# A change to a kernel

A Trainium2 kernel in raw Bass. Each change is traced through the code before it is run; then its result is given, and at the end why.

## The inputs

From the reference program:

~~~python
kernel_name = 'mk_perceiver_d2_seqx_r4_a83f61'
~~~

The reference program's inputs, by name, type and shape:

~~~text
x: float32 [16, 64, 256]
ctx_1024: float32 [16, 1601, 256]
mask_B_ik0: int32 [16]
mask_Bx1xSxS2_fk0: float32 [16, 1, 64, 1601]
L0_xattn_Wq: float32 [256, 256]
L0_xattn_Wk: float32 [256, 256]
L0_xattn_Wv: float32 [256, 256]
L0_xattn_Wo: float32 [256, 256]
L0_attn_time_decay: float32 [256]
L0_attn_time_first: float32 [256]
L0_attn_Wk_t: float32 [256, 256]
L0_attn_Wv_t: float32 [256, 256]
L0_attn_Wr_t: float32 [256, 256]
L0_attn_Wk_c: float32 [1024, 256]
L0_attn_Wv_c: float32 [256, 1024]
L0_attn_Wr_c: float32 [256, 256]
L0_attn_ln1_g: float32 [256]
L0_attn_ln1_b: float32 [256]
L0_attn_ln2_g: float32 [256]
L0_attn_ln2_b: float32 [256]
L0_attn_mix_k: float32 [256]
L0_attn_mix_v: float32 [256]
L0_attn_mix_r: float32 [256]
L0_attn_cmix_k: float32 [256]
L0_attn_cmix_r: float32 [256]
L0_ffn_Wr: float32 [256, 8]
L0_ffn_W1: float32 [8, 256, 1024]
L0_ffn_b1: float32 [8, 1024]
L0_ffn_W2: float32 [8, 1024, 256]
L0_ffn_b2: float32 [8, 256]
L1_xattn_Wq: float32 [256, 256]
L1_xattn_bq: float32 [256]
L1_xattn_Wk: float32 [256, 256]
L1_xattn_bk: float32 [256]
L1_xattn_Wv: float32 [256, 256]
L1_xattn_bv: float32 [256]
L1_xattn_Wo: float32 [256, 256]
L1_xattn_bo: float32 [256]
L1_attn_Wq: float32 [256, 256]
L1_attn_Wk: float32 [256, 128]
L1_attn_Wv: float32 [256, 128]
L1_attn_Wo: float32 [256, 256]
L1_attn_lambda_q1: float32 [8]
L1_attn_lambda_k1: float32 [8]
L1_attn_lambda_q2: float32 [8]
L1_attn_lambda_k2: float32 [8]
L1_attn_rms_w: float32 [16]
L1_ffn_w_router: float32 [256]
L1_ffn_w_block: float32 [256, 256]
~~~

## The kernel

This version passes the check below. Parts that the changes do not touch are left out, as marked.

~~~python
from contextlib import ExitStack
import numpy as np
import concourse.bass as bass
from concourse import mybir
F32 = mybir.dt.float32
F32R = mybir.dt.float32r
ACT = mybir.ActivationFunctionType
ALU = mybir.AluOpType
AX = mybir.AxisListType
P = 128
NB, T, D, KEYS = 16, 64, 256, 1601
TOK = NB * T
NT = TOK // P
HALVES = D // P
BANK = 512
PAIRS = 8
PW = 32
KT = (KEYS + P - 1) // P
KPAD = KEYS + 1
# ... lines 20 to 22 left out
def shape_constants():
    r = np.arange(P)
    parts = []
    def put(name, a):
# ... lines 27 to 29 left out
        CONST[name] = (sum(x.shape[1] for x in parts), a.shape[1])
        parts.append(full)
    put("ident", np.eye(P))
# ... lines 33 to 50 left out
    return np.concatenate(parts, axis=1)
# ... lines 52 to 65 left out
def counted(eng, sem):
    at = [0]
    def link(ins):
        at[0] += 1
        ins.then_inc(sem, 1)
        eng.wait_ge(sem, at[0])
# ... lines 72 to 86 left out
def norm_stage(nc, chip, x, y, yT, weights, products=None, affine=None, twice=False, tag=""):
    with ExitStack() as ctx:
        def sb(name, shape, dt=F32):
            return ctx.enter_context(nc.sbuf_tensor(name + tag, shape, dt))
# ... lines 91 to 126 left out
        def _(act):
# ... lines 128 to 132 left out
            for q in range(2):
                for h in range(HALVES):
                    act.wait_ge(turned, 2 * q + h + 1)
                    src = ps[2 * q + h][:, :]
                    if affine is None:
                        nc.scalar.activation(yT(h, q), src, ACT.Copy)
# ... lines 139 to 142 left out
        def _(pe):
            for q in range(2):
                for n in range(4 * q, 4 * q + 4):
                    pe.wait_ge(y_ready, n + 1)
                    for h in range(HALVES):
                        ins = nc.tensor.transpose(ps[2 * q + h][:, P * (n % 4):P * (n % 4) + P],
                                                  z[:, n, P * h:P * h + P], chip.ident)
# ... lines 150 to 153 left out
def query_stage(nc, chip, yT, wq, bq, scale, qT, wk, wv, split, tag):
    with ExitStack() as ctx:
# ... lines 156 to 159 left out
        def _(pe):
            for h in range(HALVES):
                for q in range(2):
                    for c in range(HALVES):
                        ins = nc.tensor.matmul(ps[2 * h + q][:, :], wq[:, c, P * h:P * h + P],
                                               yT[:, c, BANK * q:BANK * q + BANK], start=c == 0, stop=c == 1)
                    ins.then_inc(done, 1)
        @block.vector
        def _(dve):
            for h in range(HALVES):
                for q in range(2):
                    dve.wait_ge(done, 2 * h + q + 1)
                    nc.vector.tensor_scalar(qT[:, h, BANK * q:BANK * q + BANK], ps[2 * h + q][:, :],
                                            bq[:, h:h + 1], scale, ALU.add, ALU.mult)
        @block.gpsimd
        def _(pool):
            link = counted(pool, chain)
            for w, (hi, lo) in zip((wk, wv), split):
                link(nc.gpsimd.tensor_copy(hi[:, :, :], w[:, :, :]))
# ... lines 179 to 185 stand in the diff
        def sb(name, shape, dt=F32):
            return ctx.enter_context(nc.sbuf_tensor(name + tag, shape, dt))
        def sem(name):
            return chip.sem(name + tag)
        xh, xl = sb("ctx_hi", [P, HALVES, KPAD], F32R), sb("ctx_lo", [P, HALVES, KPAD], F32R)
        kh, kl = sb("k_hi", [P, KPAD], F32R), sb("k_lo", [P, KPAD], F32R)
        stack = [sb(f"k_stack{i}", [P, 4, KPAD], F32R) for i in range(2)]
        v = [sb(f"v{i}", [P, KT * PAIRS, VP]) for i in range(2)]
# ... lines 194 to 203 stand in the diff
            pick = sb("pick", [P, P], F32R)
        SC = [ctx.enter_context(nc.psum_tensor(f"scores{i}{tag}", [P, BANK], F32)) for i in range(3)]
        ST = [ctx.enter_context(nc.psum_tensor(f"scoresT{i}{tag}", [P, BANK], F32)) for i in range(2)]
        PJ = [ctx.enter_context(nc.psum_tensor(f"project{i}{tag}", [P, BANK], F32)) for i in range(2)]
        OUT = ctx.enter_context(nc.psum_tensor("values" + tag, [P, HALVES, P], F32))
        raw_in = [sem(f"raw_in{i}") for i in range(2)]
        ctx_hi_done, ctx_ready, waits_passed = sem("ctx_hi_done"), sem("ctx_ready"), sem("waits_passed")
        set_up, q_hi_done, q_split, q_ready = sem("set_up"), sem("q_hi_done"), sem("q_split"), sem("q_ready")
        q_in = sem("q_in")
        mask_in, mask_step, mask_ready = [sem(f"mask_in{i}") for i in range(2)], sem("mask_step"), sem("mask_ready")
        k_projected, v_projected, k_hi_done = sem("k_projected"), sem("v_projected"), sem("k_hi_done")
        project_free = [sem(f"project_free{i}") for i in range(2)]
        stacked = [sem("stacked_a"), sem("stacked_b")]
        scored, score_free, max_step, max_ready = sem("scored"), sem("score_free"), sem("max_step"), sem("max_ready")
        scoredT, exp_done, values_done, out_kept = sem("scoredT"), sem("exp_done"), sem("values_done"), sem("out_kept")
        out_step, sp_passed, dve_passed = sem("out_step"), sem("sp_passed"), sem("dve_passed")
        block = ctx.enter_context(nc.Block())
        K_SLOT = {1: 0, 3: 1, 7: 2, 11: 3}
# ... lines 222 to 234 left out
        def unit(m, par, half, kind, k):
            index = (FIRST if is_int(m, 0) else LATER).index((kind, k)) + 15 * par
            return index % 2, 15 * half + index // 2
        def score_unit(n, h, k):
            if is_int(n, 0) and h == 0:
                return 17 + k - 1
            return 36 * n + 18 * h + 16 + k
        def bodies(eng, body, tail):
            body(0, 0, 0)
            for n in range(1, NB):
                body(n, n % 2, n // 2)
            tail()
        def bodies_ahead(eng, body):
            body(0, 0, 0)
            for n in range(1, NB - 1):
                body(n, n % 2, n // 2)
        def ahead(n, k):
            return not (isinstance(n, int) and n + k >= NB)
        @block.sync
        def _(sp):
            def context(m, j):
                if not (is_int(m, 0) and j < 2):
                    sp.wait_ge(ctx_ready, 4 * m + j - 1)
                sp.dma_start(raw[j % 2][:, :, 0:width(j)],
                             ctxT[bass.ds(m, 1), :, BANK * j:BANK * j + width(j)].rearrange(
                                 "a (c p) k -> p (a c) k", p=P)).then_inc(raw_in[j % 2], 16)
            def queries(m):
                sp.wait_ge(q_split, m + 1)
                for a in range(3):
                    for j in range(4):
                        sp.dma_start(qc[PW * a:PW * a + PW, j::4, :],
                                     qhl[PW * j:PW * j + PW, a // 2, :, :].bitcast(F32)).then_inc(q_in, 16)
            def keys(m, par, half, h, piece):
                for k in (4 * h + 2 * piece, 4 * h + 2 * piece + 1):
                    bank, before = unit(m, par, half, "k", k)
                    sp.wait_ge(project_free[bank], before + 1)
# ... lines 271 to 273 left out
                cols = slice(CUT, KPAD) if piece else slice(0, CUT)
                for a in range(3):
                    for j in range(4):
                        sp.dma_start(stack[h][PW * a:PW * a + PW, j, cols].bitcast(F32),
                                     (kl if a == 1 else kh)[PW * j:PW * j + PW, cols].bitcast(F32)).then_inc(stacked[piece], 16)
            def masks(m, par, later):
                if later:
                    sp.wait_ge(score_free, score_unit(m - 2, 1, 0))
                for k in range(2):
                    sp.dma_start(mf[par][T * k:T * k + T, :],
                                 mask[bass.ds(m, 1), :, :].rearrange("a q k -> (a q) k")).then_inc(mask_in[par], 16)
            context(0, 0)
            context(0, 1)
            if masked:
# ... lines 288 to 295 left out
            if masked:
# ... lines 297 to 302 left out
            def body(n, par, half):
# ... lines 304 to 307 left out
                if ahead(n, 1):
                    keys(n + 1, 1 - par, half + par, 0, 0)
                    keys(n + 1, 1 - par, half + par, 0, 1)
                if ahead(n, 2):
                    if masked:
# ... lines 313 to 315 left out
                if ahead(n, 1):
                    keys(n + 1, 1 - par, half + par, 1, 0)
                    keys(n + 1, 1 - par, half + par, 1, 1)
            bodies_ahead(sp, body)
            sp.wait_ge(ctx_ready, 4 * NB)
# ... lines 321 to 323 left out
        def _(pool):
# ... lines 325 to 327 left out
            def context(m, reuse):
                for j in range(4):
                    w, cols = width(j), slice(BANK * j, BANK * j + width(j))
# ... lines 331 to 334 left out
                    nc.gpsimd.tensor_copy(xh[:, :, cols], raw[j % 2][:, :, 0:w]).then_inc(ctx_hi_done, 1)
                    passed(ctx_hi_done, 4 * m + j + 1)
                    nc.gpsimd.tensor_tensor(xl[:, :, cols], raw[j % 2][:, :, 0:w], xh[:, :, cols].bitcast(F32),
                                            ALU.subtract).then_inc(ctx_ready, 1)
            def split_queries(m):
                now = qT[:, :, bass.ds(T * m, T)]
# ... lines 341 to 354 left out
            def masks(m, par, half):
                passed(mask_in[par], 32 * half + 32)
# ... lines 357 to 363 left out
            nc.gpsimd.memset(xh[:, :, KEYS:KPAD].bitcast(F32), 0.0).then_inc(set_up, 1)
            nc.gpsimd.memset(xl[:, :, KEYS:KPAD].bitcast(F32), 0.0).then_inc(set_up, 1)
# ... lines 366 to 369 left out
            if masked:
                masks(0, 0, 0)
            context(1, True)
            def body(n, par, half):
# ... lines 374 to 376 left out
                if masked:
                    masks(n + 1, 1 - par, half + par)
# ... lines 379 to 382 left out
        def _(pe):
            def k_unit(m, par, half, k):
                chunk, h = k % 4, k // 4
                bank, before = unit(m, par, half, "k", k)
                pe.wait_ge(ctx_ready, 4 * m + chunk + 1)
                after(pe, project_free[bank], before)
                for c in range(HALVES):
                    cols, outs = slice(BANK * chunk, BANK * chunk + even(chunk)), slice(P * h, P * h + P)
                    ins = split_products(nc, PJ[bank][:, 0:even(chunk)], (wk[0][:, c, outs], wk[1][:, c, outs]),
                                         (xh[:, c, cols], xl[:, c, cols]), c == 0, c == 1)
                ins.then_inc(k_projected, 1)
            def v_unit(m, par, half, u):
                bank, before = unit(m, par, half, "v", u)
                pe.wait_ge(ctx_ready, 4 * m + u // 2 + 1)
                after(pe, project_free[bank], before)
                for t in range(2 * u, min(2 * u + 2, KT)):
                    cols = slice(P * t, P * t + rows(t))
                    for c in range(HALVES):
                        ins = split_products(nc, PJ[bank][0:rows(t), D * (t % 2):D * (t % 2) + D],
                                             (xh[:, c, cols], xl[:, c, cols]),
                                             (wv[0][:, c, :], wv[1][:, c, :]), c == 0, c == 1)
                ins.then_inc(v_projected, 1)
            def score(m, par, h, k, bank, before):
                chunk, j = k // 4, k % 4
                cols = slice(BANK * chunk, BANK * chunk + even(chunk))
                if k == 0 and h == 0:
                    pe.wait_ge(q_ready, m + 1)
                if k in (0, 8):
                    pe.wait_ge(stacked[k // 8], 192 * (2 * m + h) + 192)
                after(pe, score_free, before - 2)
                nc.tensor.matmul(SC[bank][:, 0:even(chunk)], qs[par][0:96, 4 * h + j, :], stack[h][0:96, j, cols],
                                 start=True, stop=True).then_inc(scored, 1)
# ... lines 415 to 427 stand in the diff
                bank, cols = (h + t) % 2, slice(P * t, P * t + rows(t))
                if t == 0:
                    pe.wait_ge(score_free, score_unit(n, h, 0) if not is_int(n, 0) or h else 17)
                    if masked and h == 0:
                        pe.wait_ge(mask_ready, n + 1)
                after(pe, exp_done, at - 1)
                if masked:
                    nc.tensor.matmul(ST[bank][0:r, :], mb[par][:, cols], pick[:, :].rearrange("p (a c) -> p a c", a=1).to_broadcast([P, 4, P]),
                                     start=True, stop=False, skip_group_check=True)
                for j in range(4):
                    ins = nc.tensor.matmul(ST[bank][0:r, P * j:P * j + P], stack[h][:, j, cols],
                                           qs[par][:, 4 * h + j, :], start=not masked, stop=True,
                                           skip_group_check=masked)
# ... lines 441 to 447 stand in the diff
                    bank, before = unit(n, par, half, "v", t // 2)
                    pe.wait_ge(project_free[bank], before + 1)
                pe.wait_ge(exp_done, at + 1)
                for a in range(2):
                    for j in range(4):
                        ins = nc.tensor.matmul(OUT[PW * j:PW * j + PW, h, T * a:T * a + T],
                                               v[par][0:r, PAIRS * t + 4 * h + j, 16 * a:16 * a + PW],
# ... lines 455 to 461 stand in the diff
                v_unit(0, 0, 0, u)
            for k in range(4, 8):
                k_unit(0, 0, 0, k)
            for k in range(16):
                score(0, 0, 0, k, k % 3, k)
            turn_max(0, 1, 16)
            def group(n, par, half, h):
                last_batch, last = is_int(n, NB - 1), is_int(n, NB - 1) and h == 1
                first = is_int(n, 0) and h == 0
                nm, npar, nh = (n, par, 1) if h == 0 else (n + 1, 1 - par, 0)
                for t in range(KT):
                    if t == 0 and h:
                        values(n, par, half, 0, KT - 1)
                    elif t == 0 and not first:
                        values(n - 1, 1 - par, half + par - 1, 1, KT - 1)
                    scoresT(n, par, h, t)
# ... lines 478 to 484 stand in the diff
                        v_unit(n + 1, 1 - par, half + par, V_SLOT[h][t])
# ... lines 486 to 499 stand in the diff
            def k_hi(m, par, half, k):
                chunk, h = k % 4, k // 4
                bank, _ = unit(m, par, half, "k", k)
                cols = slice(BANK * chunk, BANK * chunk + even(chunk))
                act.wait_ge(k_projected, 8 * m + k + 1)
                if chunk in (0, 2) and not (is_int(m, 0) and h == 0):
                    act.wait_ge(stacked[chunk // 2], 192 * (2 * m + h))
                nc.scalar.activation(kh[:, cols], PJ[bank][:, 0:even(chunk)], ACT.Identity,
                                     bias=bk[:, h:h + 1]).then_inc(k_hi_done, 1)
            def v_copy(m, par, half, u):
                bank, _ = unit(m, par, half, "v", u)
                tiles, r = min(2, KT - 2 * u), rows(2 * u)
                act.wait_ge(v_projected, 7 * m + u + 1)
                if u == 0 and not (isinstance(m, int) and m < 2):
                    act.wait_ge(values_done, 26 * m - 26)
                pairs = v[par][0:r, 2 * PAIRS * u:2 * PAIRS * u + PAIRS * tiles, :].rearrange("p i (a c) -> p i a c", c=16)
                nc.scalar.activation(pairs[:, :, 0::2, :],
                                     PJ[bank][0:r, 0:D * tiles].rearrange("p (i a c) -> p i a c", a=2, c=16),
                                     ACT.Copy).then_inc(project_free[bank], 1)
            def exp(n, par, h, t):
# ... lines 520 to 531 stand in the diff
                v_copy(0, 0, 0, u)
            for k in range(4, 8):
                k_hi(0, 0, 0, k)
            def body(n, par, half):
                last_batch = is_int(n, NB - 1)
                for h in range(HALVES):
                    for t in range(KT):
                        exp(n, par, h, t)
                        if t == 0 and not (is_int(n, 0) and h == 0):
                            keep_out(2 * n + h - 1, 1 - h)
                        if t in K_SLOT and not last_batch:
                            k_hi(n + 1, 1 - par, half + par, 4 * h + K_SLOT[t])
                        if t in V_SLOT[h] and not last_batch:
                            v_copy(n + 1, 1 - par, half + par, V_SLOT[h][t])
            bodies(act, body, lambda: keep_out(2 * NB - 1, 1))
        @block.vector
        def _(dve):
            def k_lo(m, par, half, k):
                chunk, h = k % 4, k // 4
                bank, _ = unit(m, par, half, "k", k)
                cols = slice(BANK * chunk, BANK * chunk + even(chunk))
                dve.wait_ge(k_hi_done, 8 * m + k + 1)
                nc.vector.scalar_tensor_tensor(kl[:, cols], PJ[bank][:, 0:even(chunk)], bk[:, h:h + 1],
                                               kh[:, cols].bitcast(F32), ALU.add,
                                               ALU.subtract).then_inc(project_free[bank], 1)
            def largest(par, k, bank, before):
                chunk, j = k // 4, k % 4
                dve.wait_ge(scored, before + 1)
                w = width(chunk)
                if masked:
                    dve.sem_inc(dve_passed, 1)
                    nc.vector.tensor_tensor_reduce(
                        SC[bank][:, 0:w], SC[bank][:, 0:w], mf[par][:, BANK * chunk:BANK * chunk + w], 1.0, NEG,
                        ALU.add, ALU.max, parts[:, j, chunk:chunk + 1]).then_inc(score_free, 1)
# ... lines 566 to 578 stand in the diff
                nc.vector.tensor_tensor(
                    qs[par][96:P, 4 * h:4 * h + 4, :],
                    SC[bank][96:P, 0:P].rearrange("p (j c) -> p j c", j=1).to_broadcast([PW, 4, P]),
                    chip.cst("max_rows")[96:P, :].rearrange("p (j c) -> p j c", c=1).to_broadcast([PW, 4, P]),
                    ALU.mult).then_inc(score_free, 1)
# ... lines 584 to 605 stand in the diff
                k_lo(0, 0, 0, k)
            if masked:
                dve.wait_ge(mask_step, 1)
            for k in range(16):
                largest(0, k, k % 3, k)
            negate(0, 16)
            place_max(0, 0, 1, 16)
            def body(n, par, half):
                for h in range(HALVES):
                    last_batch, last = is_int(n, NB - 1), is_int(n, NB - 1) and h == 1
                    first = is_int(n, 0) and h == 0
                    nm, npar, nh = (n, par, 1) if h == 0 else (n + 1, 1 - par, 0)
                    for t in range(KT):
                        if t in K_SLOT and not last_batch:
                            k_lo(n + 1, 1 - par, half + par, 4 * h + K_SLOT[t])
                        if t == 2 and not first:
                            pn, ph = (n, 0) if h else (n - 1, 1)
                            finish(pn, ph, 2 * n + h - 1, 1, score_unit(n, h, 0))
                        if t == 2 and h == 1 and masked and not last:
                            dve.wait_ge(mask_step, 2 * n + 3)
                        if t in S_SLOT and not last:
                            for k in S_SLOT[t]:
                                largest(npar, k, (2 + k) % 3, score_unit(n, h, 1 + k))
                        if t == KT - 1 and not last:
                            negate(2 * n + h + 1, score_unit(n, h, 17))
                            place_max(npar, nh, 0, score_unit(n, h, 17))
            bodies(dve, body, lambda: finish(NB - 1, 1, 2 * NB - 1, 2, score_unit(NB - 1, 1, 1)))
def output_stage(nc, chip, attnT, wo, bo_row, late_in, loads, tag):
    with ExitStack() as ctx:
# ... lines 635 to 639 left out
        def _(pe):
# ... lines 641 to 643 left out
            for n in range(NT):
                out = ps[n // 2][:, D * (n % 2):D * (n % 2) + D]
                for c in range(HALVES):
                    ins = nc.tensor.matmul(out, attnT[:, c, P * n:P * n + P], wo[:, c, :], start=c == 0,
# ... lines 648 to 660 left out
def rwkv_stage(nc, chip, dram, tag):
    F = 4 * D
    FC = F // P
    with ExitStack() as ctx:
        def sb(name, shape, dt=F32):
            return ctx.enter_context(nc.sbuf_tensor(name + tag, shape, dt))
        y, shifted = sb("y", [P, NT, D]), sb("shifted", [P, HALVES, NB, T + 1])
        cols = {n: sb(n, [P, HALVES]) for n in ("ln1_g", "ln1_b", "ln2_g", "ln2_b", "time_first")}
# ... lines 669 to 675 left out
        weights = [(t[:, :], dram["L0_attn_" + n]) for n, t in cols.items()]
# ... lines 677 to 680 left out
        def target(h, q):
            return shifted[:, h, NB // 2 * q:NB // 2 * q + NB // 2, 1:T + 1]
        norm_stage(nc, chip, chip.x, y, target, weights, affine=(cols["ln1_g"], cols["ln1_b"]), twice=True, tag=tag)
        time_mix(nc, chip, y, shifted, mixes, cols["time_first"], wt, tag)
        with nc.sbuf_tensor("z2" + tag, [P, NT, D], F32) as z:
            norm_stage(nc, chip, y, z, target, [], affine=(cols["ln2_g"], cols["ln2_b"]), tag=tag + "2")
        channel_mix(nc, chip, y, shifted, mixes, wt["Wr_c"], wkc, wvc, tag)
def mix_tokens(nc, eng, link, shifted, mixes, rest, i, mixed, part):
    for h in range(HALVES):
        now, before = shifted[:, h, :, 1:T + 1], shifted[:, h, :, 0:T]
        view = mixed[:, h, :].rearrange("p (b t) -> p b t", t=T)
        link(nc.vector.tensor_scalar(part[:, :, :], before, rest[:, i, h:h + 1], None, ALU.mult))
        link(nc.vector.scalar_tensor_tensor(view, now, mixes[:, i, h:h + 1], part[:, :, :], ALU.mult, ALU.add))
def time_mix(nc, chip, y, shifted, mixes, first, wt, tag):
    EPS = 1e-8
    with ExitStack() as ctx:
        def sb(name, shape, dt=F32):
            return ctx.enter_context(nc.sbuf_tensor(name + tag, shape, dt))
# ... lines 699 to 701 left out
        mixed, part = [sb(f"mixed{i}", [P, HALVES, TOK]) for i in range(3)], sb("part", [P, NB, T])
# ... lines 703 to 705 left out
        pp = sb("pp", [P, NB, T + 1])
        p2, a, b, aa, e1, e2 = [sb(n, [P, TOK]) for n in ("p2", "a", "b", "aa", "e1", "e2")]
        ps = [ctx.enter_context(nc.psum_tensor(f"tm{i}{tag}", [P, BANK], F32)) for i in range(8)]
        chain, mixed_ready, projected, kept = sem("chain"), sem("mixed_ready"), sem("projected"), sem("kept")
# ... lines 710 to 717 left out
        def _(dve):
# ... lines 719 to 723 left out
            nc.vector.tensor_copy(seq(restart[:, :]), chip.cst("restart").rearrange("p (o t) -> p o t", o=1)
                                  .to_broadcast([P, NB, T]))
            nc.vector.memset(pp[:, :, 0:1], NEG)
            link(nc.vector.memset(seq(gap[:, :])[:, :, 0:1], NEG))
            for h in range(HALVES):
                k, v, r = [t[:, h, :] for t in kvr]
                before = pp[:, :, 0:T]
                dve.wait_ge(kept, 2 * h + 2)
# ... lines 732 to 743 left out
                link(nc.vector.tensor_tensor(seq(p2[:, :]), before, seq(k), ALU.max))
                nc.vector.tensor_tensor(seq(a[:, :]), before, seq(p2[:, :]), ALU.subtract).then_inc(a_in, 1)
                nc.vector.tensor_tensor(b[:, :], k, p2[:, :], ALU.subtract).then_inc(b_in, 1)
                dve.wait_ge(b_in, h + 1)
                link(nc.vector.scalar_tensor_tensor(seq(p2[:, :]), seq(k), first[:, h:h + 1], before,
                                                    ALU.add, ALU.max))
                nc.vector.tensor_tensor(seq(e1[:, :]), before, seq(p2[:, :]), ALU.subtract).then_inc(e1_in, 1)
                nc.vector.scalar_tensor_tensor(e2[:, :], k, first[:, h:h + 1], p2[:, :], ALU.add,
                                               ALU.subtract).then_inc(e2_in, 1)
                dve.wait_ge(kept, 4 + 2 * h + 2)
# ... lines 754 to 766 left out
                dve.wait_ge(kept, 8 + 2 * h + 2)
# ... lines 768 to 774 left out
        def _(pe):
            for i, n in enumerate(("Wk_t", "Wv_t", "Wr_t")):
                pe.wait_ge(mixed_ready, i + 1)
                for h in range(HALVES):
                    for q in range(2):
                        bank = 4 * (i % 2) + 2 * h + q
                        if i == 2:
                            pe.wait_ge(kept, 2 * h + q + 1)
                        for c in range(HALVES):
                            ins = nc.tensor.matmul(ps[bank][:, :], wt[n][:, c, P * h:P * h + P],
                                                   mixed[i][:, c, BANK * q:BANK * q + BANK], start=c == 0, stop=c == 1)
                        ins.then_inc(projected, 1)
            pe.wait_ge(kept, 12)
            for h in range(HALVES):
                pe.wait_ge(wkv_ready, h + 1)
                for n in range(NT):
                    ins = nc.tensor.transpose(ps[n // 2][:, D * (n % 2) + P * h:D * (n % 2) + P * h + P],
                                              kvr[2][:, h, P * n:P * n + P], chip.ident)
# ... lines 793 to 795 left out
        def _(act):
            for i in range(3):
                for h in range(HALVES):
                    for q in range(2):
                        act.wait_ge(projected, 4 * i + 2 * h + q + 1)
                        nc.scalar.activation(kvr[i][:, h, BANK * q:BANK * q + BANK],
                                             ps[4 * (i % 2) + 2 * h + q][:, :],
                                             ACT.Sigmoid if i == 2 else ACT.Copy).then_inc(kept, 1)
            for h in range(HALVES):
                for t, before, f, after in ((e, e_in, ACT.Exp, e_out), (gap, gap_in, ACT.Exp, gap_out),
# ... lines 806 to 808 left out
                    act.wait_ge(before, h + 1)
                    nc.scalar.activation(t[:, :], t[:, :], f).then_inc(after, 1)
def channel_mix(nc, chip, y, shifted, mixes, wrc, wkc, wvc, tag):
    FC = wvc.shape[1]
    with ExitStack() as ctx:
        def sb(name, shape, dt=F32):
            return ctx.enter_context(nc.sbuf_tensor(name + tag, shape, dt))
        def sem(name):
            return chip.sem(name + tag)
        rest, part = sb("crest", [P, 5, HALVES]), sb("cpart", [P, NB, T])
# ... lines 819 to 884 left out
def experts_stage(nc, chip, dram, tag):
# ... lines 886 to 888 left out
    with ExitStack() as ctx:
        def sb(name, shape, dt=F32):
            return ctx.enter_context(nc.sbuf_tensor(name + tag, shape, dt))
# ... lines 892 to 923 left out
        def _(sp):
            def body(e, par):
                after(sp, w1_ready, e)
                sp.dma_start(w1r[:, :, :], w1_d[bass.ds(e, 1), :, :].rearrange("a (c p) n -> p (a c) n", p=P)
                             ).then_inc(w1_in, 16)
                after(sp, gelu_done, 16 * (e - 1))
                sp.dma_start(b1[par][:, :], b1_d[bass.ds(e, 1), :, :].rearrange("a p f -> p (a f)")
                             ).then_inc(b1_in[par], 16)
                after(sp, w2_ready, e)
                sp.dma_start(w2r[:, :, :], w2_d[bass.ds(e, 1), :, :].rearrange("a (f p) n -> p (a f) n", p=P)
# ... lines 934 to 957 left out
        def _(pe):
            def up(e, par, part):
                pe.wait_ge(w1_ready, e + 1)
                for f in range(FC):
                    u = 16 * e + FC * part + f
                    after(pe, gelu_done, u - 3)
                    for c in range(HALVES):
                        cols, toks = slice(P * f, P * f + P), slice(BANK * part, BANK * part + BANK)
                        ins = split_products(nc, hid[f % 4][:, :], (w1[par][0][:, c, cols], w1[par][1][:, c, cols]),
                                             (yh[:, c, toks], yl[:, c, toks]), c == 0, c == 1)
                    ins.then_inc(hid_done, 1)
            def down(e, par, part):
                pe.wait_ge(w2_ready, e + 1)
                pe.wait_ge(g_ready, 16 * e + FC * part + FC)
                for t in range(4):
                    k = 2 * e + part
                    pe.wait_ge(added, 4 * k + t + 1)
                    for f in range(FC):
                        cols = slice(P * t, P * t + P)
                        ins = split_products(nc, out[t][:, D * part:D * part + D],
                                             (gh[part][:, f, cols], gl[part][:, f, cols]),
# ... lines 979 to 1001 left out
        def _(dve):
            dve.sem_inc(added, 4)
            def add(e, part):
                for t in range(4):
# ... lines 1006 to 1008 left out
                    nc.vector.scalar_tensor_tensor(tile, out[t][:, D * part:D * part + D],
                                                   gate[:, 4 * part + t, bass.ds(e, 1)], tile, ALU.mult,
# ... lines 1011 to 1026 left out
def route(nc, chip, yT, yh, yl, wr, gate, b2, tag):
    E = 8
    with ExitStack() as ctx:
        def sb(name, shape, dt=F32):
            return ctx.enter_context(nc.sbuf_tensor(name + tag, shape, dt))
# ... lines 1032 to 1050 left out
        def _(pe):
# ... lines 1052 to 1057 left out
            for n in range(NT):
                ins = nc.tensor.transpose(pt[n // 4][0:E, P * (n % 4):P * (n % 4) + P], gate[:, n, :], chip.ident)
# ... lines 1060 to 1070 left out
        def _(dve):
# ... lines 1072 to 1074 left out
            link(nc.vector.tensor_reduce(col[0][:, :], logits[:, :, :], AX.X, ALU.max))
            nc.vector.tensor_tensor(logits[:, :, :], logits[:, :, :], wide(col[0]), ALU.subtract).then_inc(shifted_l, 1)
            dve.wait_ge(exps, 1)
            link(nc.vector.tensor_reduce(col[0][:, :], logits[:, :, :], AX.X, ALU.max))
            link(nc.vector.tensor_reduce(col[1][:, :], logits[:, :, :], AX.X, ALU.add))
# ... lines 1080 to 1084 left out
            link(nc.vector.tensor_reduce(col[2][:, :], key[:, :, :], AX.X, ALU.max))
# ... lines 1086 to 1095 left out
def differential_stage(nc, chip, dram, tag):
    U, S, KV, HD = 16, T, 8, 8
    LAMBDA_INIT = 0.8 - 0.6 * float(np.exp(-0.3 * 12))
    with ExitStack() as ctx:
        def sb(name, shape, dt=F32):
            return ctx.enter_context(nc.sbuf_tensor(name + tag, shape, dt))
# ... lines 1102 to 1115 left out
        qT, kT, v = sb("qT", [P, 2, TOK]), sb("kT", [P, TOK]), sb("v", [P, NB, P])
        heads = sb("heads", [P, NB, P])
        unit_weight = sb("unit_weight", [P, U])
        with ExitStack() as c2:
            twice = c2.enter_context(nc.sbuf_tensor("twice" + tag, [P, HALVES, NB, 2, T], F32))
# ... lines 1121 to 1135 left out
            def _(pe):
                for i in range(3):
                    for q in range(2):
                        for sw in range(2):
                            bank = (4 * i + 2 * q + sw) % 8
# ... lines 1141 to 1143 left out
                            for c in range(HALVES):
                                ins = nc.tensor.matmul(pj[bank][:, :], w[:, c, :], yT[:, c, BANK * q:BANK * q + BANK],
# ... lines 1146 to 1148 left out
                for b in range(NB):
# ... lines 1150 to 1158 left out
            def _(dve):
# ... lines 1160 to 1162 left out
                nc.vector.tensor_reduce(ls[:, 0:2], lp[:, :, :], AX.X, ALU.add).then_inc(lam_in, 1)
                for i in range(3):
                    for q in range(2):
                        bank = (4 * i + 2 * q) % 8
                        dve.wait_ge(projected, 2 * i + q + 1)
                        after(dve, rotated, 2 * i + q)
                        for sw, table in enumerate(("cos", "sin")):
                            link(nc.vector.tensor_tensor(
                                rot[sw][:, :].rearrange("p (b t) -> p b t", t=T),
                                pj[bank + sw][:, :].rearrange("p (b t) -> p b t", t=T),
                                chip.cst(table).rearrange("p (o t) -> p o t", o=1).to_broadcast([P, NB // 2, T]),
# ... lines 1174 to 1184 left out
            def _(act):
                act.wait_ge(lam_in, 1)
                nc.scalar.activation(ls[:, 0:2], ls[:, 0:2], ACT.Exp).then_inc(lam_out, 1)
                for i in range(4):
                    act.wait_ge(v_done, i + 1)
                    nc.scalar.activation(v[:, 4 * i:4 * i + 4, :], pj[4 + i][:, :].rearrange("p (a c) -> p a c", c=P),
                                         ACT.Copy)
        causal_maps(nc, chip, qT, kT, v, heads, unit_weight, tag)
        ALL = NB * KV
        with ExitStack() as c3:
            sq = c3.enter_context(nc.sbuf_tensor("sq" + tag, [P, NB, P], F32))
# ... lines 1196 to 1203 left out
            def _(act):
# ... lines 1205 to 1207 left out
                for i in range(4):
                    act.wait_ge(turned, i + 1)
                    nc.scalar.activation(
                        qT[:, :, 4 * T * i:4 * T * i + 4 * T].rearrange("p r (b t) -> p b r t", t=T),
                        pt[i][:, :].rearrange("p (b r t) -> p b r t", r=2, t=T), ACT.Copy)
            @block.vector
            def _(dve):
# ... lines 1215 to 1217 left out
                link(nc.vector.tensor_reduce(ms[:, :], groups(sq), AX.X, ALU.add))
# ... lines 1219 to 1227 left out
            def _(pe):
                pe.wait_ge(normed, 1)
                for b in range(NB):
                    ins = nc.tensor.transpose(pt[b // 4][:, P * (b % 4):P * (b % 4) + P], heads[:, b, :], chip.ident)
# ... lines 1232 to 1234 left out
def causal_maps(nc, chip, qT, kT, v, heads, unit_weight, tag):
    U, KV, HD = 16, 8, 8
    with ExitStack() as ctx:
        def sb(name, shape, dt=F32):
            return ctx.enter_context(nc.sbuf_tensor(name + tag, shape, dt))
# ... lines 1240 to 1247 left out
        ps = [ctx.enter_context(nc.psum_tensor(f"ds{i}{tag}", [P, 2 * BANK], F32)) for i in range(2)]
        pt = [ctx.enter_context(nc.psum_tensor(f"dt{i}{tag}", [P, BANK], F32)) for i in range(2)]
        po = [ctx.enter_context(nc.psum_tensor(f"do{i}{tag}", [P, BANK], F32)) for i in range(2)]
        blocks_ready, scored, shifted, exp_done, waits_passed = (sem("blocks_ready"), sem("scored"), sem("shifted"),
                                                                 sem("exp_done"), sem("waits_passed"))
        taken, maxed, weight_step, diffed, turned, moved, valued, kept = [
            sem("m_" + n) for n in ("taken", "maxed", "weight_step", "diffed", "turned", "moved", "valued", "kept")]
# ... lines 1255 to 1257 left out
        def bodies(eng, body):
            body(0, 0)
            body(1, 1)
            with eng.Fori(1, NB // 2) as i:
# ... lines 1262 to 1266 left out
        def _(pool):
# ... lines 1268 to 1270 left out
            def body(b, par):
                if known(b, 2):
                    passed(scored, b - 1)
                nc.gpsimd.tensor_tensor(kb[par][:, :, :],
                                        kT[:, bass.ds(T * b, T)].rearrange("p (o t) -> p o t", o=1)
                                        .to_broadcast([P, U, T]), wide(chip.cst("unit_rows")), ALU.mult)
                nc.gpsimd.tensor_copy(qs[par][:, :].rearrange("p (r t) -> p r t", t=T), qT[:, :, bass.ds(T * b, T)])
                if known(b, 2):
                    passed(valued, b - 1)
                nc.gpsimd.tensor_tensor(vs[par][:, :], v[:, bass.ds(b, 1), :].rearrange("p o c -> p (o c)"),
# ... lines 1281 to 1286 left out
        def _(pe):
            def scores(b, par):
# ... lines 1289 to 1294 left out
                ins.then_inc(scored, 1)
            def values(b, par):
                pe.wait_ge(diffed, b + 1)
                for c in range(4):
                    ins = nc.tensor.transpose(pt[par][:, P * c:P * c + P],
                                              diff[par][:, 2 * c:2 * c + 2, :].rearrange("p k t -> p (k t)"),
                                              chip.ident)
                ins.then_inc(turned, 1)
                pe.wait_ge(moved, b + 1)
                after(pe, kept, b - 1)
                for c in range(4):
                    ins = nc.tensor.matmul(po[par][:, 4 * HD * c:4 * HD * c + 4 * HD], dT[par][:, c, :],
                                           vs[par][:, 4 * HD * c:4 * HD * c + 4 * HD], start=True, stop=True)
                ins.then_inc(valued, 1)
            def body(b, par):
                scores(b, par)
                if known(b, 1):
                    values(b - 1, 1 - par)
            bodies(pe, body)
            values(NB - 1, 1)
        @block.scalar
        def _(act):
            def move(b, par):
                act.wait_ge(turned, b + 1)
                nc.scalar.activation(dT[par][:, :, :], pt[par][:, :].rearrange("p (a c) -> p a c", c=P),
                                     ACT.Copy).then_inc(moved, 1)
# ... lines 1321 to 1326 left out
            move(NB - 1, 1)
        @block.vector
        def _(dve):
            def take(b, par):
                dve.wait_ge(scored, b + 1)
# ... lines 1332 to 1336 left out
                nc.vector.tensor_reduce(mx[:, par, :], sc[par][:, :, :], AX.X, ALU.max).then_inc(maxed, 1)
            def weigh(b, par):
# ... lines 1339 to 1342 left out
                step(nc.vector.tensor_reduce(sm[:, par, :], sc[par][:, :, :], AX.X, ALU.add), 1)
# ... lines 1344 to 1349 left out
            def keep(b, par):
                dve.wait_ge(valued, b + 1)
                nc.vector.tensor_scalar(heads[:, bass.ds(b, 1), :].rearrange("p o c -> p (o c)"), po[par][:, 0:P],
                                        1.0, None, ALU.mult).then_inc(kept, 1)
# ... lines 1354 to 1360 left out
            keep(NB - 2, 0)
            weigh(NB - 1, 1)
            keep(NB - 1, 1)
def depths_stage(nc, chip, dram, tag):
    KEPT = float(int(T * 0.75))
    with ExitStack() as ctx:
        def sb(name, shape, dt=F32):
            return ctx.enter_context(nc.sbuf_tensor(name + tag, shape, dt))
# ... lines 1369 to 1376 left out
        own, others, above, equal = [sb(n, [P, NT, T]) for n in ("own", "others", "above", "equal")]
# ... lines 1378 to 1387 left out
        def _(pe):
# ... lines 1389 to 1395 left out
            nc.tensor.matmul(pr[:, :], chip.cst("same_sequence"), own[:, :, :].rearrange("p n t -> p (n t)"),
# ... lines 1397 to 1404 left out
        def _(dve):
# ... lines 1406 to 1408 left out
            link(nc.vector.tensor_reduce(score[:, :], prod[:, :, :], AX.X, ALU.add))
            nc.vector.tensor_tensor(own[:, :, :], table("own_column"), wide(score, T), ALU.mult).then_inc(own_ready, 1)
            dve.wait_ge(spread, 1)
            link(nc.vector.tensor_copy(others[:, :, :], pr[:, :].rearrange("p (n t) -> p n t", t=T)))
            link(nc.vector.tensor_tensor(own[:, :, :], table("own_column"), others[:, :, :], ALU.mult))
            link(nc.vector.tensor_reduce(mine[:, :], own[:, :, :], AX.X, ALU.add))
# ... lines 1415 to 1418 left out
            link(nc.vector.tensor_reduce(rank[:, :], above[:, :, :], AX.X, ALU.add))
# ... lines 1420 to 1428 left out
def cross_stage(nc, chip, dram, layer, tag, mask):
    with ExitStack() as ctx:
        def sb(name, shape, dt=F32):
            return ctx.enter_context(nc.sbuf_tensor(name + tag, shape, dt))
        qT, raw = sb("qT", [P, HALVES, TOK]), [sb(f"raw{i}", [P, HALVES, BANK]) for i in range(2)]
        bq, bk, bv = sb("bq", [P, HALVES]), sb("bk", [P, HALVES]), sb("bv", [P, HALVES])
# ... lines 1435 to 1438 left out
        with ExitStack() as ctx2:
            split = [[ctx2.enter_context(nc.sbuf_tensor(n + tag, [P, HALVES, D], F32R))
                      for n in (w + "_hi", w + "_lo")] for w in ("wk", "wv")]
            with ExitStack() as ctx3:
# ... lines 1443 to 1447 left out
                if mask is not None:
                    weights += [(t[:, :], dram[layer + n]) for t, n in
                                ((bq, "bq"), (bk, "bk"), (bv, "bv"))]
                else:
                    zero_tiles(nc, [bq, bk, bv], tag)
                norm_stage(nc, chip, chip.x, y, lambda h, q: yT[:, h, BANK * q:BANK * q + BANK], weights, tag=tag)
                query_stage(nc, chip, yT, wq, bq, 1.0 if mask is None else 0.25, qT, wk, wv, split, tag)
            cross_attention(nc, chip, dram["ctxT"], qT, qT, *split, bk, bv, mask, raw, late, late_in, tag)
# ... lines 1456 to 1472 left out
def build(nc, dram, out):
    with ExitStack() as ctx:
        chip = Chip(nc)
        chip.x = ctx.enter_context(nc.sbuf_tensor("x", [P, NT, D], F32))
        chip.const = ctx.enter_context(nc.sbuf_tensor("const", list(CONSTANTS.shape), F32))
        chip.cst = lambda name: chip.const[:, CONST[name][0]:CONST[name][0] + CONST[name][1]]
        chip.ident = chip.cst("ident")
# ... lines 1480 to 1498 left out
COLUMNS = ["L0_attn_" + n for n in ("ln1_g", "ln1_b", "ln2_g", "ln2_b", "time_first", "mix_k", "mix_v", "mix_r",
                                     "cmix_k", "cmix_r")] + ["L1_xattn_" + n for n in ("bq", "bk", "bv")]
def laid_out(inputs):
    a = {k: np.asarray(v) for k, v in inputs.items()}
    o = {"x": a["x"].reshape(NT, P, D), "constants": CONSTANTS, "ctxT": a["ctx_1024"].transpose(0, 2, 1),
         "mask": a["mask_Bx1xSxS2_fk0"].reshape(NB, T, KEYS)}
# ... lines 1505 to 1521 left out
def kernel(**inputs):
# ... lines 1523 to 1530 left out
    return run_bass_kernel_spmd(nc, [{"in_" + k: v for k, v in arrays.items()}], core_ids=[0]).results[0]["out"].reshape(NB, T, D)
~~~

## The check

Each version is built for the chip and then run in the instruction-level simulator with its race detector on. The run must end, and the outputs must be finite and agree with the reference within bounds. A version can fail by a data race, a semaphore race, a deadlock, NaN or inf, wrong values, a read of memory that it has not written, or a refusal by the build. The simulator fills memory that was never written with NaN and refuses most reads of bytes that still belong to an earlier tile.

## Change 1, to the kernel above

~~~diff
--- before.py
+++ after.py
@@ -179,7 +179,7 @@
                 nc.gpsimd.tensor_tensor(lo[:, :, :], w[:, :, :], hi[:, :, :].bitcast(F32), ALU.subtract)
 def cross_attention(nc, chip, ctxT, qT, attnT, wk, wv, bk, bv, mask, raw, late, late_in, tag):
     masked = mask is not None
-    RING = 2
+    RING = 3
     CUT = 2 * BANK
     VP = 48
     with ExitStack() as ctx:
@@ -194,10 +194,9 @@
         eT = [sb(f"exp{i}", [P, BANK]) for i in range(RING)]
         qhl, qc = sb("q_hi_lo", [P, 2, HALVES, T], F32R), sb("q_rows", [P, PAIRS, T])
         qs = [sb(f"q_stack{i}", [P, PAIRS, P], F32R) for i in range(2)]
-        turn, eye = sb("neg_max_cols", [P, P], F32R), sb("eye", [P, P], F32R)
-        parts, neg = sb("max_parts", [P, 4, 4]), sb("neg_max", [P, 4])
-        kept = [sb(f"out_copy{i}", [P, P]) for i in range(2)]
-        rec, scaled, own0 = sb("rec", [P, P]), sb("scaled", [P, P]), sb("own0", [P, T])
+        turn = sb("neg_max_cols", [P, PW])
+        parts, high = sb("max_parts", [P, 4, 4]), sb("neg_max_hi", [P, 4], F32R)
+        kept, rec, own0 = sb("out_copy", [P, P]), sb("rec", [P, P]), sb("own0", [P, T])
         if masked:
             mf = [sb(f"mask_scaled{i}", [P, KEYS]) for i in range(2)]
             mb = [sb(f"mask_hi_lo{i}", [P, KPAD], F32R) for i in range(2)]
@@ -415,13 +414,13 @@
             def turn_max(group, bank, before):
                 pe.wait_ge(max_ready, group + 1)
                 after(pe, score_free, before - 2)
-                nc.tensor.matmul(SC[bank][:, 0:P], turn[:, :], eye[:, :], start=True, stop=True).then_inc(scored, 1)
-            def spread_sums(group, slot, bank, before):
+                nc.tensor.matmul(SC[bank][96:P, 0:P], turn[:, :], chip.ident, start=True, stop=True).then_inc(scored, 1)
+            def spread_sums(group, bank, before):
                 pe.wait_ge(out_kept, group + 1)
                 after(pe, score_free, before - 2)
                 for a in range(2):
                     ins = nc.tensor.matmul(SC[bank][:, T * a:T * a + T], chip.cst(f"sum_rows{a}"),
-                                           kept[slot][:, T * a:T * a + T], start=True, stop=True)
+                                           kept[:, T * a:T * a + T], start=True, stop=True)
                 ins.then_inc(scored, 1)
             def scoresT(n, par, h, t):
                 at, r = 26 * n + 13 * h + t, rows(t)
@@ -441,7 +440,7 @@
                 ins.then_inc(scoredT, 1)
             def values(n, par, half, h, t):
                 at, r = 26 * n + 13 * h + t, rows(t)
-                slot = (2 * par + h + t) % RING
+                slot = at % RING
                 if t == 0:
                     after(pe, out_kept, 2 * n + h)
                 if h == 0 and t % 2 == 0:
@@ -455,7 +454,7 @@
                                                eT[slot][0:r, P * j + T * a:P * j + T * a + T],
                                                start=t == 0 and a == 0, stop=t == KT - 1, skip_group_check=True)
                 ins.then_inc(values_done, 1)
-            pe.wait_ge(set_up, 9 if masked else 8)
+            pe.wait_ge(set_up, 8 if masked else 7)
             for k in range(4):
                 k_unit(0, 0, 0, k)
             for u in range(7):
@@ -478,7 +477,7 @@
                     if t in K_SLOT and not last_batch:
                         k_unit(n + 1, 1 - par, half + par, 4 * h + K_SLOT[t])
                     if t == 2 and not first:
-                        spread_sums(2 * n + h - 1, 1 - h, 1, score_unit(n, h, 0))
+                        spread_sums(2 * n + h - 1, 1, score_unit(n, h, 0))
                     if t == KT - 1 and not last:
                         turn_max(2 * n + h + 1, 0, score_unit(n, h, 17))
                     if t in V_SLOT[h] and not last_batch:
@@ -486,14 +485,15 @@
                     if t in S_SLOT and not last:
                         for k in S_SLOT[t]:
                             score(nm, npar, nh, k, (2 + k) % 3, score_unit(n, h, 1 + k))
-                    if t:
+                    if t and t % 2 == 0:
+                        values(n, par, half, h, t - 2)
                         values(n, par, half, h, t - 1)
             def body(n, par, half):
                 group(n, par, half, 0)
                 group(n, par, half, 1)
             def tail():
                 values(NB - 1, 1, NB // 2 - 1, 1, KT - 1)
-                spread_sums(2 * NB - 1, 1, 2, score_unit(NB - 1, 1, 1))
+                spread_sums(2 * NB - 1, 2, score_unit(NB - 1, 1, 1))
             bodies(pe, body, tail)
         @block.scalar
         def _(act):
@@ -520,12 +520,12 @@
                 at, r = 26 * n + 13 * h + t, rows(t)
                 act.wait_ge(scoredT, at + 1)
                 after(act, values_done, at - RING + 1)
-                nc.scalar.activation(eT[(2 * par + h + t) % RING][0:r, :], ST[(h + t) % 2][0:r, :],
+                nc.scalar.activation(eT[at % RING][0:r, :], ST[(h + t) % 2][0:r, :],
                                      ACT.Exp).then_inc(exp_done, 1)
             def keep_out(group, slot):
                 act.wait_ge(values_done, 13 * group + 13)
-                act.wait_ge(out_step, 3 * group + 1)
-                nc.scalar.activation(kept[slot][:, :], OUT[:, slot, :], ACT.Copy).then_inc(out_kept, 1)
+                act.wait_ge(out_step, 3 * group + 4)
+                nc.scalar.activation(kept[:, :], OUT[:, slot, :], ACT.Copy).then_inc(out_kept, 1)
             for k in range(4):
                 k_hi(0, 0, 0, k)
             for u in range(7):
@@ -566,13 +566,13 @@
                 else:
                     nc.vector.reduce_max(parts[:, j, chunk:chunk + 1], SC[bank][:, 0:w], AX.X).then_inc(score_free, 1)
             def negate(group, before):
-                cols = turn[:, 96:112].rearrange("p (j k) -> p j k", k=4)
+                cols = turn[:, 0:16].rearrange("p (j k) -> p j k", k=4)
                 dve.wait_ge(score_free, before)
-                nc.vector.tensor_reduce(neg[:, :], parts[:, :, :], AX.X, ALU.max, negate=True).then_inc(max_step, 1)
+                nc.vector.tensor_reduce(cols[:, :, 0], parts[:, :, :], AX.X, ALU.max, negate=True).then_inc(max_step, 1)
                 dve.wait_ge(max_step, 2 * group + 1)
-                nc.vector.tensor_copy(cols[:, :, 0], neg[:, :]).then_inc(max_step, 1)
+                nc.vector.tensor_copy(high[:, :], cols[:, :, 0]).then_inc(max_step, 1)
                 dve.wait_ge(max_step, 2 * group + 2)
-                nc.vector.tensor_tensor(cols[:, :, 1], neg[:, :], cols[:, :, 0].bitcast(F32),
+                nc.vector.tensor_tensor(cols[:, :, 1], cols[:, :, 0], high[:, :].bitcast(F32),
                                         ALU.subtract).then_inc(max_ready, 1)
             def place_max(par, h, bank, before):
                 dve.wait_ge(scored, before + 1)
@@ -584,22 +584,22 @@
             def finish(n, h, group, bank, before):
                 own = chip.cst("head_of_pair")
                 dve.wait_ge(scored, before + 1)
+                dve.wait_ge(out_step, 3 * group + 6)
                 nc.vector.reciprocal(rec[:, :], SC[bank][:, 0:P]).then_inc(score_free, 1)
                 dve.wait_ge(score_free, before + 1)
-                nc.vector.tensor_tensor(scaled[:, :], kept[h][:, :], rec[:, :], ALU.mult).then_inc(out_step, 1)
+                nc.vector.tensor_tensor(rec[:, :], kept[:, :], rec[:, :], ALU.mult).then_inc(out_step, 1)
                 dve.wait_ge(out_step, 3 * group + 7)
-                nc.vector.tensor_scalar(own0[:, :], scaled[:, 0:T], own[:, 0:1], bv[:, h:h + 1], ALU.mult,
+                nc.vector.tensor_scalar(own0[:, :], rec[:, 0:T], own[:, 0:1], bv[:, h:h + 1], ALU.mult,
                                         ALU.add).then_inc(out_step, 1)
                 dve.wait_ge(out_step, 3 * group + 8)
-                nc.vector.scalar_tensor_tensor(attnT[:, h, bass.ds(T * n, T)], scaled[:, T:P], own[:, 1:2], own0[:, :],
+                nc.vector.scalar_tensor_tensor(attnT[:, h, bass.ds(T * n, T)], rec[:, T:P], own[:, 1:2], own0[:, :],
                                                ALU.mult, ALU.add).then_inc(out_step, 1)
             dve.sem_inc(out_step, 6)
             for s in stack:
                 nc.vector.memset(s[96:P, :, :].bitcast(F32), 1.0).then_inc(set_up, 1)
             for s in v:
                 nc.vector.memset(s[:, :, 16:32], 1.0).then_inc(set_up, 1)
-            nc.vector.memset(turn[:, :].bitcast(F32), 0.0).then_inc(set_up, 1)
-            nc.vector.tensor_copy(eye[:, :], chip.ident).then_inc(set_up, 1)
+            nc.vector.memset(turn[:, :], 0.0).then_inc(set_up, 1)
             if masked:
                 nc.vector.tensor_copy(pick[:, :], chip.cst("same_query")).then_inc(set_up, 1)
             for k in range(8):
~~~

### Trace

1. The diff, hunk by hunk.
   - `RING` goes from 2 to 3: one more `eT` tile.
   - Tiles: `turn` becomes F32 `[P, PW]`; `eye`, `neg` and `scaled` go; `high` F32R `[P,4]` is new; `kept` becomes one tile.
   - `turn_max` writes `SC[bank][96:P, 0:P]` with `chip.ident`; `spread_sums` loses `slot`.
   - `values` takes `at % RING`.
   - PE waits for `set_up` 8 or 7.
   - The PE `group` loop runs `values` in pairs on even t.
   - `exp` uses `at % RING`; `keep_out` waits `3 * group + 4`.
   - `negate` writes `turn` and `high` directly.
   - `finish` gains a wait and works in `rec`.
   - The set-up drops `eye`.

2. The `eT` ring. Both sides index with `at = 26*n + 13*h + t`, and the printed `bodies` passes Python integers, so slots are plain numbers. For n=0, h=0 the slots are 0,1,2,0,... up to at=12 → 0; group 1 starts at 13 → 1. At the last, at=415 → 1. Can `exp` overwrite a slot still being read? `after(act, values_done, at - RING + 1)` asks for at−2, which is the count after values(at−3), the slot's previous user. For at=3 it asks for 1, for at=415 for 413. `values` waits `exp_done` at+1 before reading. The ring is closed on both sides.

3. Pairs of `values`. KT is 13, t runs 0..12. At t=2 values 0,1 run, at t=4 values 2,3, at t=12 values 10,11; value 12 runs at the next group's t=0, or in `tail`. Each runs once, in order, so `start=t == 0` and `stop=t == KT - 1` still bracket the group.

4. Does the delay lock PE and ACT? With a group's base B, scoresT(2) needs `exp_done` B+1. exp(0) needs `values_done` B−2, already met by the earlier group. At t=2 values(1) needs exp(1), which needs B−1, also met. scoresT(4) needs exp(2) done, which needs `values_done` B; value 12 of the previous group ran at t=0. At t=4 values(3) needs exp(3), which needs B+1, supplied at t=2. At t=12 values(11) needs exp(11), which needs B+9; values through 9 ran at t=10, giving B+10. With a ring of 2 exp(3) would have needed B+2, which t=2 also supplies. No cycle here.

5. Do ACT's other jobs close a cycle? After exp(t), `k_hi` and `v_copy` at slot t wait for PE's `k_unit` and `v_unit` of that t, issued before the pair at t. Even at odd t, exp(t) needs only value t−3, issued at t−1. `v_copy` with u=0 for m=n+1 waits `values_done` 26n, which value 12 of batch n−1, run at batch n's t=0, supplies. Nothing on ACT needs a value PE places behind it.

6. ST banks: `(h + t) % 2` has the parity of at, and scoresT waits `exp_done` at−1, the exp of at−2. Same bank, ordered.

7. One `kept`. `out_step` starts at 6; finish(g) brings 3g+7, 3g+8, 3g+9. The last reader of group g−1's `kept` is the multiply, which brings 3(g−1)+7 = 3g+4, exactly the new wait of `keep_out(g)`. PE's read for group g−1 comes earlier: finish waits on `scored` from that matmul first. For g=0 the wait of 4 is met by the 6; g=1 waits 7; g=31 waits 97 = finish(30)'s multiply. Does ACT wait on something behind itself? keep_out(g) stands in group g+1 at t=0, while finish(g−1) stands in DVE's group g at t=2. It is earlier work, so this closes too.

8. `rec` in place. The added `dve.wait_ge(out_step, 3 * group + 6)` equals finish(g−1)'s last increment, so earlier reads of `rec` and `own0` are complete before `reciprocal`. Next, the in-place multiply waits `score_free` before+1; both following reads wait 3g+7 or 3g+8. The Trainium skill says the DVE's drain does not make a same-engine read after write safe, and each such pair here has a semaphore wait. All increments of `out_step` come from DVE, in order, so ACT's wait cannot be met by a wrong one.

9. `negate`. The reduce writes `cols[:, :, 0]`, columns 0,4,8,12 of `turn`. Was PE's previous read finished? The previous `place_max` waited on `scored` of that matmul, and stands earlier on DVE. `high` and `cols[:, :, 1]` are covered by the same chain: `max_ready` → matmul → `scored`. Within the group, max_step 2g+1 orders the copy and 2g+2 the subtract; `max_ready` follows both. `neg`'s removal leaves no printed reader.

10. Is the value the same? Column 4j now holds the unrounded −max and 4j+1 holds −max − high. `place_max` multiplies by `max_rows` into `qs`, an F32R tile, so the write rounds row 96+4j to high and keeps the remainder in row 96+4j+1. The sum stays −max. Does this double count? It would if `qs` kept full F32, but it is declared `F32R`. A small rounding there would also shift numerator and denominator alike, since the exponentials are summed after the shift.

11. The matmul operands. Stationary `turn` is [128, 32], moving `chip.ident` [128, 128], both F32; the output is 32 partitions from 96. The existing `OUT[PW * j:PW * j + PW, ...]` already uses F32 at that column tile. Output row 96+m equals `turn[:, m]`, where the old column 96+m landed. `start=True` clears only that quadrant, by the Trainium skill's zero region; `place_max` reads only `SC[bank][96:P, 0:P]`. No unwritten row is read.

12. Set-up. Increments: 2 pool memsets, 2 `stack`, 2 `v`, 1 `turn` = 7, plus `pick` = 8 when masked. The old count with `eye` was 8 or 9, so the new constants agree. `turn`'s remaining columns (2, 3, 6, 7, 10, 11, 14, 15 and 16..31) get zero from `memset(turn[:, :], 0.0)`, before PE passes.

13. Space. Per partition, +2048 for `eT`; −384 `turn`, −512 `eye`, −512 `kept`, −512 `scaled`; `neg` and `high` cancel. The net is +128 bytes. The full sum needs the `const` size in lines left out, so a refusal for space cannot be excluded or shown.

14. Remaining waits: `spread_sums` waits `out_kept` group+1 before reading the one tile, and `tail` calls it with bank 2, matching `finish(..., 2, ...)`. The riskiest new access is ACT's overwrite of the single `kept`, closed by `act.wait_ge(out_step, 3 * group + 4)`. Slots, counts and values all close on printed lines; the 128 bytes of growth are the main residue. The forecast is that the check is passed.

Verdict before the run: it passes the check (chance of passing: 86 in 100).

### Result

The version passed the check.

## Why change 1 passed

A near version failed with a data race:

~~~text
RaceCondition: Single-core race (core 0)
WRITE(rec_a) without proper synchronization with prior op READ(rec_a) which is DVE instruction #930, but this WRITE is only synchronized with DVE instructions through #929.
[cut]
~~~

From that version to this one:

~~~diff
--- before.py
+++ after.py
@@ -585,4 +585,5 @@
                 own = chip.cst("head_of_pair")
                 dve.wait_ge(scored, before + 1)
+                dve.wait_ge(out_step, 3 * group + 6)
                 nc.vector.reciprocal(rec[:, :], SC[bank][:, 0:P]).then_inc(score_free, 1)
                 dve.wait_ge(score_free, before + 1)
~~~

The risky place is the reuse of `rec`: this version makes the multiply write it in place, so the last instruction of `finish`, which takes `rec[:, T:P]`, now reads it. The next `finish` overwrites it with `nc.vector.reciprocal(rec[:, :], ...)`. `dve.wait_ge(out_step, 3 * group + 6)` holds that write back: 3(g−1)+9 = 3g+6 is the last increment of the previous call.

The near version differs by this line alone, and its message reports a WRITE of `rec_a` ordered only through DVE #929 while #930 reads it. Likely #929 is the `own0` instruction, covered by the wait for `3 * group + 8`, and #930 the final `scalar_tensor_tensor`. Likely the pair is the last two calls: in earlier groups `negate` waits on `score_free` increments issued after `finish`, but group 31 has no `largest` or `negate`, so `finish` for group 30 is followed directly by the tail's. There the `scored` wait reaches back only to out_step 97, the multiply.

Before the change `rec` was last read by the multiply, which `3 * group + 7` already covered. The rule is the message's: a DVE write needs a wait or an explicit drain covering an earlier DVE read of the same bytes. Whether a chip would go wrong without it is not run.

The trace in hindsight. Step 8 decided it: it quoted the added wait, equated it with the last increment of the previous `finish`, and covered `rec` and `own0`. Step 14 ranked the single `kept` as riskiest; that wait also holds (97 for the last group), but the near run shows the break at `rec`. Step 8 did not single out the tail, where the wait is likely needed. Step 13 rested on left-out lines for the total; its net of 128 bytes recounts (2048 − 384 − 3·512), and the pass settles that the build fits. The pass also settles for this test the doubts about paired `values`, the unrounded maximum in `turn` and the 32-column matmul.

To carry over. When a change makes a temporary be written in place, find its new last reader and check that the next overwrite is ordered behind that reader, by a wait for its increment or for a later compute increment of its engine, or by an explicit drain, including in the final call, where the intervening instructions that waited are gone.
